# A change to a kernel

A Trainium2 kernel in raw Bass. Each change is traced through the code before it is run; then its result is given, and at the end why.

## The inputs

The reference program's inputs, by name, type and shape:

~~~text
r_item_emb_d128: float32 [2048, 128]
r_item_id: int32 [2048]
r_likes_level: int32 [2048]
r_views_level: int32 [2048]
r_item_seq: int32 [2048, 50]
L0_rec_item_table: float32 [91718, 128]
L0_rec_cate_table: float32 [11, 128]
L0_rec_mm_w: float32 [128, 128]
L0_rec_mm_b: float32 [128]
L0_rec_mm_ln_g: float32 [128]
L0_rec_mm_ln_b: float32 [128]
L0_rec_aw1: float32 [512, 64]
L0_rec_ab1: float32 [64]
L0_rec_aw2: float32 [64, 1]
L0_rec_ab2: float32 [1]
L0_rec_se_w1: float32 [5, 2]
L0_rec_se_b1: float32 [2]
L0_rec_se_w2: float32 [2, 5]
L0_rec_se_b2: float32 [5]
L0_rec_bil_W: float32 [4, 128, 128]
L0_rec_cross_K: float32 [2, 1920, 1920]
L0_rec_cross_bias: float32 [2, 1920]
L0_rec_w1: float32 [1920, 512]
L0_rec_b1: float32 [512]
L0_rec_ln1g: float32 [512]
L0_rec_ln1b: float32 [512]
L0_rec_w2: float32 [512, 256]
L0_rec_b2: float32 [256]
L0_rec_ln2g: float32 [256]
L0_rec_ln2b: float32 [256]
L0_rec_w3: float32 [256, 1]
L0_rec_b3: float32 [1]
~~~

## The kernel

This version passes the check below. Parts that the changes do not touch are left out, as marked.

~~~python
from contextlib import ExitStack
import concourse.bass as bass
from concourse import mybir
ALU = mybir.AluOpType
ACT = mybir.ActivationFunctionType
AX = mybir.AxisListType
F32 = mybir.dt.float32
F32R = mybir.dt.float32r
I32 = mybir.dt.int32
P = 128
EMB = 128
SEQ = 50
HID = 64
# ... lines 14 to 19 stand in the diff
NB = TPC * P
GRP = 10
SUB = 5
NG = SEQ // GRP
KG = 5
UNITS = FEATS // KG
H1 = 512
H2 = 256
# ... lines 28 to 33 stand in the diff
MASKED = -1.0e9
DMA = 16
ROWS = {}
_at = 0
for _name, _n in (("mm_b", EMB), ("mm_g", EMB), ("mm_lb", EMB), ("ab1", HID), ("aw2", HID), ("b1", H1),
                  ("b2", H2), ("se_w1", 2 * FIELDS), ("se_b1", 2), ("se_w2", 2 * FIELDS), ("se_b2", FIELDS),
# ... lines 40 to 50 left out
BLOCKS = 2 * FEATS * UNITS
STREAM = BLOCKS + FEATS
STEPS = 2 * FEATS
# ... lines 54 to 60 left out
        self.layer, self.n = (None, None) if chunk is None else divmod(k, FEATS)
# ... lines 62 to 65 left out
def make_plan():
# ... lines 67 to 74 left out
    for c in range(1, CHUNKS):
        at = open_steps + STEPS * (c - 1)
        where += [[at + k for k in ks] for ks in GROUP_STEPS[TILES[c]]]
    for t, ks in enumerate(where):
        for g, k in enumerate(ks):
            plan[k].grp = plan[k + 1].open = plan[k + 2].summed = (t, g)
        s, last = ks[0], ks[-1]
        plan[s - 3].aim = plan[s - 2].swing = plan[s - 1].share = plan[s].neg = t
        plan[max(s - 5, 0)].fetch = t
        plan[last + 2].fold = plan[last + 3].gate = plan[last + 4].lift = plan[last + 5].pair = t
# ... lines 85 to 103 stand in the diff
def build(nc, idx_d, table_d, cate_d, embT_d, rows_d, cols_d, mmw_d, aw1_d, bil_d, kx_d, w1_d, w2_d, out_d, ntiles):
    assert sum(TILES) == ntiles
# ... lines 106 to 111 stand in the diff
            return ctx.enter_context(nc.semaphore(name))
        dnn_d = nc.dram_tensor("dnn_scratch", (FEATS, P, ntiles, P), F32, kind="Internal").ap()
        img_d = nc.dram_tensor("img_scratch", (ntiles, P, EMB), F32, kind="Internal").ap()
        xps = ps("xps", [P, BANKS + 1, 512])
        FCB = BANKS
        mps = xps[:, FCB, :]
        aps = ps("aps", [P, 2 * 512])
        tps = aps[:, 0:SUB * P]
        gps = aps[:, SUB * P:(SUB + 1) * P]
# ... lines 121 to 133 stand in the diff
        teT = sb("teT", [P, 2, SUB * P])
        hidT = teT[:, 0, :]
        idx_all = sb("idx_all", [P, ntiles, SEQ + 3], I32)
        S = sb("S", [P, SBUFS, FIELDS, EMB])
# ... lines 138 to 148 left out
        cb = tiny[:, 0:2]
# ... lines 150 to 164 left out
        dn = sb("dn", [P, TPC * H1 // P, P])
# ... lines 166 to 180 left out
        bil = sb("bil", [P, 4, EMB])
# ... lines 182 to 191 left out
        def col(name, k, n=1):
            a, _ = COLS[name]
            return cols[:, a + k:a + k + n]
# ... lines 195 to 210 left out
        raw_landed = [sem(f"raw_landed{i}") for i in range(RING)]
        raw_free = sem("raw_free")
        split_free = sem("split_free")
# ... lines 214 to 226 stand in the diff
        tp_ready = sem("tp_ready")
        tp_free = sem("tp_free")
# ... lines 229 to 236 left out
        sum_done = sem("sum_done")
        scaled = sem("scaled")
# ... lines 239 to 253 left out
        dn_full = sem("dn_full")
# ... lines 255 to 263 left out
        res_ready = sem("res_ready")
        out_stored = sem("out_stored")
# ... lines 266 to 277 stand in the diff
            return e[:, g * GRP + 2 * s + u, :]
        block = ctx.enter_context(nc.Block())
        @block.sync
        def _(sp):
            sp.dma_start(idx_all[:], idx_d).then_inc(idx_in, DMA)
            sp.dma_start(dn[:].rearrange("p f b -> p (f b)"), embT_d).then_inc(img_in, DMA)
            sp.dma_start(mmw, mmw_d).then_inc(img_in, DMA)
            sp.dma_start(img_rows.rearrange("p q n -> p (q n)"), rows_d[:, 0:IMG_ROWS]).then_inc(img_in, DMA)
            sp.dma_start(rows[:], rows_d[:, IMG_ROWS:NROWS]).then_inc(consts_in, DMA)
            sp.dma_start(cols[:], cols_d).then_inc(consts_in, DMA)
# ... lines 288 to 306 stand in the diff
        @block.gpsimd
        def _(pool):
# ... lines 309 to 312 left out
            pool.wait_ge(idx_in, DMA)
            def gather(dst, table, t, s, landed):
                nc.gpsimd.indirect_dma_start(
                    out=dst, out_offset=None, in_=table,
                    in_offset=bass.IndirectOffsetOnAxis(ap=idx_all[:, t, s:s + 1], axis=0),
                ).then_inc(landed, DMA)
# ... lines 319 to 334 left out
        def _(pe):
            mm = nc.tensor.matmul
            def images():
                pe.wait_ge(img_in, 3 * DMA)
                for t in range(ntiles):
                    last = mm(xps[:, t // 4, (t % 4) * P:(t % 4 + 1) * P], dn[:, t, :], mmw, start=True, stop=True)
                last.then_inc(img_mm, 1)
            def transposes(t, g, u, swing=False):
                if u == 0:
                    pe.wait_ge(e_landed[g], (t + 1) * (DMA * GRP))
                pe.wait_ge(tp_free, 1).then_inc(tp_free, -1)
                for s in range(SUB):
                    last = nc.tensor.transpose(tps[:, s * P:(s + 1) * P], e_sub(g, u, s), ident[:])
                if swing:
                    pe.wait_ge(tgt_ready, 1).then_inc(tgt_ready, -1)
                    last = nc.tensor.transpose(gps, tgt[:], ident[:])
                last.then_inc(tp_ready, 1)
# ... lines 352 to 355 left out
            def hidden():
                pe.wait_ge(te_ready, 2).then_inc(te_ready, -2)
                pe.wait_ge(hps_free, 1).then_inc(hps_free, -1)
                for a, b in ((0, 512), (512, SUB * P)):
                    for u in range(2):
                        last = mm(hsum[u * HID:(u + 1) * HID, a:b], A12[:], eT[:, u, a:b], start=True, stop=False)
                    if b == SUB * P:
                        last.then_inc(eT_free, 2)
                    for u in range(2):
                        last = mm(hsum[u * HID:(u + 1) * HID, a:b], A3[:], teT[:, u, a:b], start=False, stop=True)
                last.then_inc(h_ready, 1)
            def score():
                pe.wait_ge(hid_ready, 1).then_inc(hid_ready, -1)
                for s in range(SUB):
                    last = mm(hscore[:, 2 * s:2 * s + 2], hidT[:, s * P:(s + 1) * P], col("aw2h", 0, 2), start=True, stop=True)
                last.then_inc(score_ready, 1)
            def head_share(t):
# ... lines 373 to 375 left out
                mm(mps[:, P:2 * P], A02[:], tT[:, par, :], start=True, stop=True)
                mm(mps[:, 2 * P:2 * P + 1], tT[:, par, :], avec[:], start=True, stop=True).then_inc(m_ready, 1)
            def tail_turn(t):
                pe.wait_ge(se_ready, 1).then_inc(se_ready, -1)
                pe.wait_ge(tp_free, 1).then_inc(tp_free, -1)
# ... lines 381 to 393 stand in the diff
                if kg == 0:
                    pe.wait_ge(bank_free, 1).then_inc(bank_free, -1)
                pe.wait_ge(w_ready, 1).then_inc(w_ready, -1)
                for i in range(KG):
                    k = kg * KG + i
                    if n == 0:
                        pe.wait_ge(x_ready, 1).then_inc(x_ready, -1)
                    wh, wl = Wh[:, kg, i * P:(i + 1) * P], Wl[:, kg, i * P:(i + 1) * P]
                    m0 = mm(out, wh, Xh[:, k, 0:nb], start=(k == 0), stop=False)
# ... lines 403 to 415 stand in the diff
                    pe.wait_ge(x_ready, 1).then_inc(x_ready, -1)
                    s = k % RING
                    for b in tiles:
                        if k == 0 and b < BANKS:
                            pe.wait_ge(bank_free, 1).then_inc(bank_free, -1)
                        elif k == 0:
                            pe.wait_ge(bank4_free, 1).then_inc(bank4_free, -1)
                        out = xps[:, b, :]
                        xh, xl = X0h[:, k, b * P:(b + 1) * P], X0l[:, k, b * P:(b + 1) * P]
                        m0 = mm(out, xh, Wh[:, s, 0:H1], start=(k == 0), stop=False)
# ... lines 426 to 436 stand in the diff
            def fc_turn1(j, bank=FCB):
                pe.wait_ge(h1n_ready, 1).then_inc(h1n_ready, -1)
                if bank == FCB:
                    pe.wait_ge(bank4_free, 1).then_inc(bank4_free, -1)
                for k in range(H1 // P):
                    last = nc.tensor.transpose(xps[:, bank, k * P:(k + 1) * P], h1[:, j, k * P:(k + 1) * P], ident[:])
                last.then_inc(fT_ready, 1)
            def fc_w2(j, bank=FCB):
# ... lines 445 to 447 left out
                for k in range(H1 // P):
                    last = mm(xps[:, bank, 0:H2], h1_T(j)[:, k, :], w2[:, k, :], start=(k == 0), stop=(k == H1 // P - 1))
                last.then_inc(fmm_ready, 1)
            def fc_turn2(pair, bank=FCB):
# ... lines 452 to 454 left out
                for k in range(H2 // P):
                    for i in range(2):
                        at = (2 * k + i) * P
                        last = nc.tensor.transpose(xps[:, bank, at:at + P], h2(2 * pair + i)[:, k * P:(k + 1) * P], ident[:])
                last.then_inc(fT_ready, 1)
            def fc_w3(T):
                pe.wait_ge(g_ready, T // 2).then_inc(g_ready, -(T // 2))
                pe.wait_ge(bank4_free, 1).then_inc(bank4_free, -1)
                for j in range(T):
                    for k in range(H2 // P):
                        last = mm(mps[:, j:j + 1], g2T(j // 2, k)[:, j % 2, :], col("w3", k), start=(k == 0),
                                  stop=(k == H2 // P - 1))
                last.then_inc(fmm_ready, 1)
            def opening_step(p):
# ... lines 469 to 476 left out
                if p.grp:
                    transposes(*p.grp, 1, p.swing is not None)
                elif p.swing is not None:
                    head_turn()
# ... lines 481 to 487 stand in the diff
                if T and 2 <= k < T + 2:
                    fc_turn1(k - 2)
                if T and k == T + 3:
                    fc_turn2(0)
                if p.lift is not None:
                    tail_turn(p.lift)
# ... lines 494 to 500 left out
                if p.grp:
                    transposes(*p.grp, 1, p.swing is not None)
                elif p.swing is not None:
# ... lines 504 to 506 left out
                products(p.chunk, p.layer, p.n, 2)
                if T and 2 <= k < T + 2:
                    fc_w2(k - 2)
                if T > 2 and k == T + 3:
                    fc_turn2(1)
# ... lines 512 to 518 stand in the diff
            for p in opening:
                if p.lift == 0:
                    pe.wait_ge(late_in, 2 * DMA)
                opening_step(p)
            for c in range(CHUNKS):
# ... lines 524 to 526 left out
            T = TILES[-1]
# ... lines 528 to 537 left out
            nc.tensor.transpose(xps[0:ntiles, FCB, 0:P], probs[:, :], ident[:]).then_inc(probsT_ready, 1)
        @block.scalar
        def _(act):
            af = nc.scalar.activation
            def done(ins):
                link(act, act_done, ins)
            def images():
                act.wait_ge(img_var, 1).then_inc(img_var, -1)
                af(img_sd, img_mv[:, :, 1], ACT.Sqrt, bias=eps[:]).then_inc(img_sd_ready, 1)
                act.wait_ge(img_norm, 1).then_inc(img_norm, -1)
                flat = dn[:].rearrange("p t n -> p (t n)")
                af(flat, flat, ACT.Gelu).then_inc(img_gelu, 1)
                act.wait_ge(img_gelu, 1).then_inc(img_gelu, -1)
                act.dma_start(img_d.rearrange("t p n -> p t n"), dn[:]).then_inc(img_stored, DMA)
                act.wait_ge(img_stored, DMA)
            def head_fetch(t):
                b = t % SBUFS
                act.dma_start(S[:, b, 3, :], img_d[t]).then_inc(img_landed[b], DMA)
# ... lines 556 to 569 left out
            def exps(g):
# ... lines 571 to 573 left out
                done(af(pw[:], sc[:, g, :], ACT.Exp, bias=nmax[:, g:g + 1], accum_out=gsum[:, g:g + 1]))
                act.sem_inc(p_ready, 1)
            def weigh(g, part):
                for s in part:
                    x = e[:, g * GRP + s, :]
                    last = af(x, x, ACT.Copy, scale=pw[:, s:s + 1])
                if s == GRP - 1:
                    last.then_inc(weighed, 1)
            def tail_gate():
# ... lines 583 to 615 stand in the diff
            def fc_sd(T):
                act.wait_ge(fvar_ready, 1).then_inc(fvar_ready, -1)
                af(fsd[:, 0:T], fmv[:, 0:T, 1], ACT.Sqrt, bias=eps[:]).then_inc(fsd_ready, 1)
            def fc_gelu1(j, bank=FCB):
                act.wait_ge(fT_ready, 1).then_inc(fT_ready, -1)
                for k in range(H1 // P):
                    last = af(h1_T(j)[:, k, :], xps[:, bank, k * P:(k + 1) * P], ACT.Gelu, scale=col("g1", k), bias=col("lb1", k))
                done(last)
# ... lines 624 to 626 left out
            def fc_gelu2(pair, bank=FCB):
                act.wait_ge(fT_ready, 1).then_inc(fT_ready, -1)
                for k in range(H2 // P):
                    last = af(g2T(pair, k), xps[:, bank, 2 * k * P:2 * (k + 1) * P].rearrange("p (t b) -> p t b", t=2),
                              ACT.Gelu, scale=col("g2", k), bias=col("lb2", k))
                done(last)
                if bank == FCB:
# ... lines 634 to 641 stand in the diff
                if p.summed:
                    weigh(p.summed[1], range(WEIGH_SPLIT, GRP))
                if p.gate is not None:
                    tail_gate()
                if p.lift is not None:
                    tail_copy(p.lift)
                if p.grp:
                    copy_eT(0)
# ... lines 650 to 663 stand in the diff
                    head_fetch(p.fetch)
                if T > 2 and k == T + 4:
# ... lines 666 to 668 left out
                if p.layer and p.n == 0:
                    x_hi(c, 0, FEATS - 1)
                if p.gate is not None:
# ... lines 672 to 688 left out
                if p.n:
                    x_hi(c, p.layer, p.n - 1)
# ... lines 691 to 695 left out
            def w1_stage(c):
                for k in range(FEATS):
# ... lines 698 to 704 stand in the diff
            act.sem_inc(eT_free, 2)
            act.wait_ge(consts_ok, 1).then_inc(consts_ok, -1)
# ... lines 707 to 715 stand in the diff
                w1_stage(c)
            T = TILES[-1]
# ... lines 718 to 724 left out
            af(probs[:], logits[:], ACT.Exp, scale=-1.0).then_inc(lexp_ready, 1)
        @block.vector
        def _(dve):
            v = nc.vector
            def done(ins):
                link(dve, dve_done, ins)
            def images():
# ... lines 732 to 736 left out
                for t in range(ntiles):
                    last = v.bn_stats(img_stats[:, t, :], dn[:, t, :])
                done(last)
                for t in range(ntiles):
                    last = v.bn_aggr(img_mv[:, t, :], img_stats[:, t, :])
                last.then_inc(img_var, 1)
                dve.wait_ge(img_sd_ready, 1).then_inc(img_sd_ready, -1)
                done(v.reciprocal(img_sd, img_sd))
                for t in range(ntiles):
                    last = v.tensor_scalar(dn[:, t, :], dn[:, t, :], img_mv[:, t, 0:1], img_sd[:, t:t + 1],
# ... lines 747 to 749 left out
                v.tensor_tensor(dn[:], dn[:], wide(2), ALU.add).then_inc(img_norm, 1)
            def head_aim(t):
                par, b = t % 2, t % SBUFS
                dve.wait_ge(img_landed[b], (t // SBUFS + 1) * DMA)
                dve.wait_ge(feat_landed[b], (t // SBUFS + 1) * (3 * DMA))
# ... lines 755 to 764 left out
            def times_target(t, u):
                par = t % 2
                dve.wait_ge(eT_ready, 1).then_inc(eT_ready, -1)
                v.tensor_tensor(teT[:, u, :].rearrange("p (s b) -> p s b", s=SUB), eT[:, u, :].rearrange("p (s b) -> p s b", s=SUB),
                                tT[:, par:par + 1, :].to_broadcast([P, SUB, P]), ALU.mult).then_inc(te_ready, 1)
# ... lines 770 to 774 left out
            def softmax_max(t, g):
# ... lines 776 to 784 left out
                v.tensor_scalar(nmax[:, g:g + 1], gmax[:], -1.0, before, ALU.mult, ALU.min).then_inc(sc_ready, 1)
# ... lines 786 to 794 left out
            def history_sum(g, out, a, b, n):
                at = g * GRP
                x = e[:, at + a:at + a + n, :]
                v.tensor_tensor(x if out is None else out, x if out is None else e[:, at + a, :],
                                e[:, at + b:at + b + n, :] if out is None else e[:, at + b, :], ALU.add).then_inc(hist_done, 1)
# ... lines 800 to 819 left out
            def tail_fold(t):
# ... lines 821 to 831 left out
                done(v.tensor_tensor(se10[:].rearrange("p (f j) -> p f j", j=2),
                                     se2[:].rearrange("p (o j) -> p o j", o=1).to_broadcast([P, FIELDS, 2]), w2v, ALU.mult))
                done(v.tensor_reduce(g5[:], se10[:].rearrange("p (f j) -> p f j", j=2), AX.X, ALU.add))
                done(v.tensor_tensor(g5[:], g5[:], row("se_b2"), ALU.add))
                dve.sem_inc(gate_ready, 1)
            def tail_gate_apply(t):
                b = t % SBUFS
                dve.wait_ge(gexp_ready, 1).then_inc(gexp_ready, -1)
                done(v.tensor_scalar(g5[:], g5[:], 1.0, None, ALU.add))
                done(v.reciprocal(g5[:], g5[:]))
# ... lines 842 to 866 stand in the diff
            def w_out():
                dve.wait_ge(lo_done, 1).then_inc(lo_done, -1)
                dve.sem_inc(w_ready, 1)
                dve.sem_inc(raw_free, 1)
            def r_lo(c, k):
                rs = raw_slot["r", c, k]
                dve.wait_ge(hi_done, 1).then_inc(hi_done, -1)
                done(v.tensor_tensor(X0l[:, k, 0:span(c)], raw[:, rs, 0:span(c)], X0h[:, k, 0:span(c)].bitcast(F32), ALU.subtract))
# ... lines 875 to 907 stand in the diff
                done(v.bn_aggr(fmv[:, j, :], fstats[:]))
# ... lines 909 to 911 left out
            def fc_norm(j, x):
                return v.tensor_scalar(x, x, fmv[:, j, 0:1], frstd[:, j:j + 1], ALU.subtract, ALU.mult)
# ... lines 914 to 931 left out
            def h1_bias(b):
                done(v.tensor_tensor(h1[:, b, :], xps[:, b, :], row("b1"), ALU.add))
                dve.sem_inc(bank_free if b < BANKS else bank4_free, 1)
            def h1_rest(c):
                dve.wait_ge(mm_done, 1).then_inc(mm_done, -1)
                for b in range(1, TILES[c]):
                    h1_bias(b)
                if TILES[c] < BANKS:
                    dve.sem_inc(bank_free, BANKS - TILES[c])
            def opening_step(p):
                if p.neg is not None:
                    head_neg(p.neg)
                if p.summed:
                    history(*p.summed)
# ... lines 946 to 952 stand in the diff
                    times_target(p.grp[0], 0)
                    times_target(p.grp[0], 1)
                if p.gate is not None:
                    tail_gate_apply(p.gate)
                if p.fold is not None:
# ... lines 958 to 969 stand in the diff
                    x_sum(c, prev[2])
# ... lines 971 to 977 left out
                if p.neg is not None:
# ... lines 979 to 989 left out
                unit_out(c, 3 * k + 1)
# ... lines 991 to 997 stand in the diff
                    times_target(p.grp[0], 0)
# ... lines 999 to 1004 left out
                if p.gate is not None:
# ... lines 1006 to 1022 left out
            def w1_stage(c):
                for k in range(FEATS):
                    if k == 0:
                        x_sum(c, FEATS - 1)
                        x_scale(c, 1, FEATS - 1)
                        x_end(c, 1, FEATS - 1)
                    if k == FEATS - 1:
                        dve.wait_ge(mm_done, 1).then_inc(mm_done, -1)
                        h1_bias(0)
                    unit(c, BLOCKS + k)
# ... lines 1033 to 1039 stand in the diff
            dve.sem_inc(bank4_free, 1)
            dve.sem_inc(hps_free, 1)
            done(v.memset(eps[:], EPS))
            dve.wait_ge(consts_in, (NCONST - 1) * DMA)
            done(v.tensor_tensor(A02[:, 0:HID], aw1[:, 0, :], aw1[:, 2, :], ALU.add))
            done(v.tensor_copy(A02[:, HID:2 * HID], A02[:, 0:HID]))
            part = xnew[:, 4 * HID:5 * HID]
            done(v.tensor_tensor(part, A02[:, 0:HID], row("aw2"), ALU.mult))
            done(v.tensor_reduce(avec[:], part, AX.X, ALU.add))
            done(v.tensor_tensor(part, row("ab1"), row("aw2"), ALU.mult))
            done(v.tensor_reduce(aconst[:], part, AX.X, ALU.add))
            done(v.tensor_tensor(aconst[:], aconst[:], row("ab2"), ALU.add))
            done(v.tensor_copy(A3[:], aw1[:, 3, :]))
            done(v.tensor_tensor(A12[:], aw1[:, 1, :], aw1[:, 2, :], ALU.subtract))
            done(v.tensor_scalar(col("cb", 0, FEATS), col("cb", 0, FEATS), 1.0, None, ALU.add))
            dve.sem_inc(consts_ok, 2)
            dve.wait_ge(idx_in, DMA)
# ... lines 1057 to 1066 stand in the diff
                    step(p)
                w1_stage(c)
            c, T = CHUNKS - 1, TILES[-1]
            fc_stats(0, h1[:, 0, :])
            dve.wait_ge(mm_done, 1).then_inc(mm_done, -1)
# ... lines 1072 to 1074 left out
            if T < BANKS:
                dve.sem_inc(bank_free, BANKS - T)
# ... lines 1077 to 1092 left out
def kernel(**inputs):
# ... lines 1094 to 1125 left out
    for name, a in host.items():
        a = np.ascontiguousarray(a)
        arrays[f"in_{name}"] = a
        args.append(nc.dram_tensor(f"in_{name}", a.shape, mybir.dt.from_np(a.dtype), kind="ExternalInput").ap())
# ... lines 1130 to 1133 left out
~~~

## The check

Each version is built for the chip and then run in the instruction-level simulator with its race detector on. The run must end, and the outputs must be finite and agree with the reference within bounds. A version can fail by a data race, a semaphore race, a deadlock, NaN or inf, wrong values, a read of memory that it has not written, or a refusal by the build. The simulator fills memory that was never written with NaN and refuses most reads of bytes that still belong to an earlier tile. The race detector takes semaphore waits and drains, with what follows from them, as order. Queue order serves between TensorE's matmuls and transposes, except in the row-tile case below; on another engine it does not order a compute instruction's write after an earlier compute instruction's read, whatever the distance. It also counts as data races, when nothing orders them, two engines on one PSUM bank and 32-partition quadrant, reads included; two matmuls from different row tiles of one tiling mode into one bank and quadrant; and two Pool instructions in which different Q7 cores both read or both write the same 16 partitions, the cores being counted from each operand's start partition. A wait on an engine's compute instruction covers its earlier compute instructions. Most reads of SBUF or PSUM bytes last written under another tensor's name are refused, padding included.

## Change 1, to the kernel above

~~~diff
--- before.py
+++ after.py
@@ -14,6 +14,7 @@
 FIELDS = 5
 FEATS = FIELDS + FIELDS * (FIELDS - 1) // 2
 TILES = (2, 4, 4, 4, 2)
+PLAIN = (0, 4)
 CHUNKS = len(TILES)
 BASE = tuple(sum(TILES[:c]) for c in range(CHUNKS))
 TPC = max(TILES)
@@ -28,6 +29,7 @@
 RING = 3
 SBUFS = 3
 BANKS = 3
+FSLOTS = 6
 EPS = 1e-5
 WEIGH_SPLIT = 4
 LEAST = -3.0e38
@@ -85,19 +87,40 @@
         if t >= SBUFS:
             assert max(s - 5, 0) > where[t - SBUFS][-1] + 4
     return plan[:open_steps], [plan[open_steps + STEPS * c:open_steps + STEPS * (c + 1)] for c in range(CHUNKS)]
+def next_rows(c, k):
+    n = c + 1
+    if n == CHUNKS:
+        return []
+    if n in PLAIN:
+        return [("x", n, k // KG - 1)] if k and k % KG == 0 else []
+    items = [("w", n, k - (FEATS - 2))] if k >= FEATS - 2 else []
+    if k:
+        items.append(("r", n, k - 1))
+    if k == FEATS - 1:
+        items.append(("r", n, k))
+    return items
 def load_order():
-    order = [("w", 0), ("w", 1)]
+    order = []
     for c in range(CHUNKS):
-        if c:
-            order.append(("r", c, FEATS - 1))
         for b in range(STREAM):
-            w = c * STREAM + b
-            if w + 2 < CHUNKS * STREAM:
-                order.append(("w", w + 2))
-            k = b - BLOCKS
-            if k > 0 and c + 1 < CHUNKS:
-                order.append(("r", c + 1, k - 1))
+            if c in PLAIN:
+                order.append(("f", c, b))
+                if c and b == 4:
+                    order.append(("x", c, UNITS - 1))
+                k = b - BLOCKS - FSLOTS + 1
+            else:
+                if b + 2 < STREAM:
+                    order.append(("w", c, b + 2))
+                k = b - BLOCKS
+            if k >= 0:
+                order += next_rows(c, k)
+        if c in PLAIN:
+            for k in range(FEATS - FSLOTS + 1, FEATS):
+                order += next_rows(c, k)
     return order
+def ahead(c, b):
+    c, b = (c, b + 2) if b + 2 < STREAM else (c + 1, b + 2 - STREAM)
+    return None if c == CHUNKS or c in PLAIN else (c, b)
 def link(eng, sem, ins):
     ins.then_inc(sem, 1)
     eng.wait_ge(sem, 1).then_inc(sem, -1)
@@ -106,6 +129,11 @@
     with ExitStack() as ctx:
         def sb(name, shape, dt=F32):
             return ctx.enter_context(nc.sbuf_tensor(name, shape, dt))
+        def sb_twice(name, shape):
+            at = -(-nc.sbuf_base // 32) * 32
+            rounded = sb(name, shape, F32R)
+            assert nc.sbuf_base == at + 4 * shape[1] * shape[2]
+            return rounded, nc.alloc_sbuf_tensor_at(name + "f", shape, F32, offset=at)
         def ps(name, shape):
             return ctx.enter_context(nc.psum_tensor(name, shape, F32))
         def sem(name):
@@ -121,13 +149,13 @@
         hps = ps("hps", [P, 2 * 512])
         hsum = hps[:, 0:SUB * P]
         hscore = hps[:, SUB * P:SUB * P + GRP]
-        X0h = sb("X0h", [P, FEATS, NB], F32R)
+        X0h, X0f = sb_twice("X0h", [P, FEATS, NB])
         X0l = sb("X0l", [P, FEATS, NB], F32R)
-        X1h = sb("X1h", [P, FEATS, NB], F32R)
+        X1h, X1f = sb_twice("X1h", [P, FEATS, NB])
         X1l = sb("X1l", [P, FEATS, NB], F32R)
         raw = sb("raw", [P, RING, KG * P])
-        Wh = sb("Wh", [P, RING, KG * P], F32R)
-        Wl = sb("Wl", [P, RING, KG * P], F32R)
+        Wh, Whf = sb_twice("Wh", [P, RING, KG * P])
+        Wl, Wlf = sb_twice("Wl", [P, RING, KG * P])
         xnew = sb("xnew", [P, NB])
         e = sb("e", [P, NG * GRP, EMB])
         eT = sb("eT", [P, 2, SUB * P])
@@ -214,13 +242,15 @@
         hi_done = sem("hi_done")
         w_ready = sem("w_ready")
         x_ready = sem("x_ready")
+        x_landed = [sem(f"x_landed{u}") for u in range(UNITS)]
+        f_landed = [sem(f"f_landed{i}") for i in range(FSLOTS + RING)]
+        f_free = sem("f_free")
         x0_free = sem("x0_free")
         bank_free = sem("bank_free")
         mm_done = sem("mm_done")
         xnew_ready = sem("xnew_ready")
         xhi_done = sem("xhi_done")
         dnn_stored = sem("dnn_stored")
-        dn_free = sem("dn_free")
         feat_landed = [sem(f"feat_landed{i}") for i in range(SBUFS)]
         e_landed = [sem(f"e_landed{i}") for i in range(NG)]
         S_free = sem("S_free")
@@ -266,12 +296,28 @@
         NCONST = 4
         opening, chunks = make_plan()
         order = load_order()
-        raw_slot = {item: i % RING for i, item in enumerate(order)}
-        TOTAL = CHUNKS * STREAM
-        def width(w):
-            return KG * P if w % STREAM < BLOCKS else H1
-        def split_slot(w):
-            return w % RING
+        ring = [item for item in order if item[0] in "wr" or (item[0] == "f" and item[1] and item[2] < RING)]
+        raw_slot = {item: i % RING for i, item in enumerate(ring)}
+        def width(b):
+            return KG * P if b < BLOCKS else H1
+        def split_slot(b):
+            return b % RING
+        def plain_slot(c, b):
+            if c == 0:
+                return (b + FSLOTS // 2) % FSLOTS
+            at = b % (FSLOTS + RING)
+            return FSLOTS + raw_slot["f", c, at] if at < RING else at - RING
+        def plain_block(c, b):
+            i = plain_slot(c, b)
+            if i >= FSLOTS:
+                return raw[:, i - FSLOTS, :]
+            return (Wlf if i % 2 else Whf)[:, i // 2, :]
+        def plain_x(layer, k, a, b):
+            return (X1f if layer else X0f)[:, k, a:b]
+        def tail_out(t, a, b):
+            if t < TILES[0]:
+                return X0f[:, a:b, t * P:(t + 1) * P]
+            return dn[:, a:b, :]
         def span(c):
             return TILES[c] * P
         def e_sub(g, u, s):
@@ -288,19 +334,35 @@
             sp.dma_start(aw1, aw1_d.rearrange("(q p) n -> p q n", p=P)).then_inc(consts_in, DMA)
             sp.dma_start(bil[:], bil_d.rearrange("i d e -> d i e")).then_inc(late_in, DMA)
             sp.dma_start(w2[:], w2_d.rearrange("(k p) n -> p k n", p=P)).then_inc(late_in, DMA)
-            for item in order:
-                slot = raw_slot[item]
-                sp.wait_ge(raw_free, 1).then_inc(raw_free, -1)
-                if item[0] == "w":
-                    c, b = divmod(item[1], STREAM)
-                    src = kx_d[b] if b < BLOCKS else w1_d[(b - BLOCKS) * P:(b - BLOCKS + 1) * P, :]
-                    sp.dma_start(raw[:, slot, 0:width(item[1])], src).then_inc(raw_landed[slot], DMA)
+            for kind, c, i in order:
+                src = None
+                if kind in "wf":
+                    src = kx_d[i] if i < BLOCKS else w1_d[(i - BLOCKS) * P:(i - BLOCKS + 1) * P, :]
+                if kind == "w":
+                    slot = raw_slot["w", c, i]
+                    sp.wait_ge(raw_free, 1).then_inc(raw_free, -1)
+                    sp.dma_start(raw[:, slot, 0:width(i)], src).then_inc(raw_landed[slot], DMA)
+                elif kind == "f":
+                    if c and i < RING:
+                        sp.wait_ge(raw_free, 1).then_inc(raw_free, -1)
+                    elif c or i >= FSLOTS:
+                        sp.wait_ge(f_free, 1).then_inc(f_free, -1)
+                    sp.dma_start(plain_block(c, i)[:, 0:width(i)], src).then_inc(f_landed[plain_slot(c, i)], DMA)
+                elif kind == "r":
+                    slot = raw_slot["r", c, i]
+                    sp.wait_ge(raw_free, 1).then_inc(raw_free, -1)
+                    if i == 0:
+                        sp.wait_ge(dnn_stored, DMA * (BASE[c] + TILES[c] - TILES[0]))
+                    src = dnn_d[i, :, BASE[c]:BASE[c] + TILES[c], :].rearrange("p t b -> p (t b)")
+                    sp.dma_start(raw[:, slot, 0:span(c)], src).then_inc(raw_landed[slot], DMA)
                 else:
-                    c, k = item[1:]
-                    if k == 0:
+                    if i == 0:
                         sp.wait_ge(dnn_stored, DMA * (BASE[c] + TILES[c] - TILES[0]))
-                    src = dnn_d[k, :, BASE[c]:BASE[c] + TILES[c], :].rearrange("p t b -> p (t b)")
-                    sp.dma_start(raw[:, slot, 0:span(c)], src).then_inc(raw_landed[slot], DMA)
+                    sp.wait_ge(x0_free, 1).then_inc(x0_free, -1)
+                    dst = X0f[:, i * KG:(i + 1) * KG, 0:span(c)].rearrange("p k (t b) -> p k t b", b=P)
+                    for k in range(KG):
+                        src = dnn_d[i * KG + k, :, BASE[c]:BASE[c] + TILES[c], :]
+                        sp.dma_start(dst[:, k], src).then_inc(x_landed[i], DMA)
             sp.wait_ge(res_ready, 1).then_inc(res_ready, -1)
             sp.dma_start(out_d, tgt[0:ntiles, :]).then_inc(out_stored, DMA)
             sp.wait_ge(out_stored, DMA)
@@ -381,13 +443,61 @@
                 for f in range(FIELDS):
                     last = nc.tensor.transpose(tps[:, f * P:(f + 1) * P], S[:, t % SBUFS, f, :], ident[:])
                 last.then_inc(tp_ready, 1)
-            def tail_bilinear():
+            def tail_bilinear(t):
                 pe.wait_ge(seT_ready, 1).then_inc(seT_ready, -1)
                 pe.wait_ge(bank4_free, 1).then_inc(bank4_free, -1)
                 for i in range(4):
-                    last = mm(mps[:, i * P:(i + 1) * P], bil[:, i, :], dn[:, i, :], start=True, stop=True)
+                    last = mm(mps[:, i * P:(i + 1) * P], bil[:, i, :], tail_out(t, i, i + 1)[:, 0, :], start=True, stop=True)
                 last.then_inc(m_ready, 1)
+            def plain_products(c, layer, n, kg):
+                nb, b = span(c), (layer * FEATS + n) * UNITS + kg
+                out = xps[:, n % BANKS, 0:nb]
+                if kg == 0:
+                    pe.wait_ge(bank_free, 1).then_inc(bank_free, -1)
+                pe.wait_ge(f_landed[plain_slot(c, b)], DMA).then_inc(f_landed[plain_slot(c, b)], -DMA)
+                rows_in = c and layer == 0
+                if rows_in and n == 0:
+                    pe.wait_ge(x_landed[kg], KG * DMA)
+                w = plain_block(c, b)
+                for i in range(KG):
+                    k = kg * KG + i
+                    if n == 0 and not rows_in:
+                        pe.wait_ge(x_ready, 1).then_inc(x_ready, -1)
+                    last = mm(out, w[:, i * P:(i + 1) * P], plain_x(layer, k, 0, nb), start=(k == 0), stop=(k == FEATS - 1))
+                    if i == 0:
+                        plain_freed(last, c, b - 1)
+                if kg == UNITS - 1:
+                    last.then_inc(mm_done, 1)
+            def plain_freed(ins, c, b):
+                if b >= 0 and b + (FSLOTS + RING if c else FSLOTS) < STREAM:
+                    ins.then_inc(f_free, 1)
+            def plain_w1(c):
+                T = TILES[c]
+                assert T <= BANKS
+                for k in range(FEATS):
+                    b = BLOCKS + k
+                    pe.wait_ge(f_landed[plain_slot(c, b)], DMA).then_inc(f_landed[plain_slot(c, b)], -DMA)
+                    pe.wait_ge(x_ready, 1).then_inc(x_ready, -1)
+                    for j in range(T):
+                        if k == 0:
+                            pe.wait_ge(bank_free, 1).then_inc(bank_free, -1)
+                        last = mm(xps[:, j, :], plain_x(0, k, j * P, (j + 1) * P), plain_block(c, b)[:, 0:H1],
+                                  start=(k == 0), stop=(k == FEATS - 1))
+                        if j == 0:
+                            plain_freed(last, c, b - 1)
+                            if c + 1 < CHUNKS and b in (STREAM - 4, STREAM - 2):
+                                last.then_inc(split_free, 1)
+                            if k == FEATS - 1:
+                                last.then_inc(mm_done, 1)
+                        if j == T - 1 and c + 1 < CHUNKS and k + 1 < FEATS:
+                            last.then_inc(x0_free, 1)
+                last.then_inc(mm_done, 1)
+                for j in range(T, BANKS):
+                    pe.wait_ge(bank_free, 1).then_inc(bank_free, -1)
             def products(c, layer, n, kg):
+                if c in PLAIN:
+                    return plain_products(c, layer, n, kg)
+                b = (layer * FEATS + n) * UNITS + kg
                 Xh, Xl = (X0h, X0l) if layer == 0 else (X1h, X1l)
                 nb = span(c)
                 out = xps[:, n % BANKS, 0:nb]
@@ -403,13 +513,17 @@
                     m1 = mm(out, wh, Xl[:, k, 0:nb], start=False, stop=False)
                     m2 = mm(out, wl, Xh[:, k, 0:nb], start=False, stop=(k == FEATS - 1))
                     if i == 0:
-                        m0.then_inc(split_free, 1)
+                        if ahead(c, b):
+                            m0.then_inc(split_free, 1)
                         if c and layer == 0 and n == 0 and kg == 0:
                             m1.then_inc(x0_free, 1)
                 if kg == UNITS - 1:
                     m2.then_inc(mm_done, 1)
             def w1_products(c):
+                if c in PLAIN:
+                    return plain_w1(c)
                 T = TILES[c]
+                plain_next = c + 1 in PLAIN
                 tiles = [b for b in (0, 1, 3, 2) if b < T]
                 for k in range(FEATS):
                     pe.wait_ge(w_ready, 1).then_inc(w_ready, -1)
@@ -426,11 +540,16 @@
                         m1 = mm(out, xh, Wl[:, s, 0:H1], start=False, stop=False)
                         m2 = mm(out, xl, Wh[:, s, 0:H1], start=False, stop=(k == FEATS - 1))
                         if b == 0:
-                            m0.then_inc(split_free, 1)
-                            if c + 1 < CHUNKS and k:
+                            if ahead(c, BLOCKS + k):
+                                m0.then_inc(split_free, 1)
+                            elif plain_next:
+                                m0.then_inc(f_free, 2)
+                            if k and (k % KG == 0 or not plain_next):
                                 m1.then_inc(x0_free, 1)
                             if k == FEATS - 1:
                                 m2.then_inc(mm_done, 1)
+                if plain_next:
+                    m1.then_inc(x0_free, 1)
                 m2.then_inc(mm_done, 1)
                 for b in range(T, BANKS):
                     pe.wait_ge(bank_free, 1).then_inc(bank_free, -1)
@@ -481,7 +600,7 @@
                 if p.share is not None:
                     head_share(p.share)
                 if p.lift is not None:
-                    tail_bilinear()
+                    tail_bilinear(p.lift)
             def step(p):
                 T, k = p.fc, p.k
                 products(p.chunk, p.layer, p.n, 0)
@@ -512,7 +631,7 @@
                 if p.share is not None:
                     head_share(p.share)
                 if p.lift is not None:
-                    tail_bilinear()
+                    tail_bilinear(p.lift)
             images()
             pe.wait_ge(ident_ok, 1)
             pe.wait_ge(consts_ok, 1)
@@ -583,33 +702,29 @@
                 act.wait_ge(gate_ready, 1).then_inc(gate_ready, -1)
                 af(g5[:], g5[:], ACT.Exp, scale=-1.0).then_inc(gexp_ready, 1)
             def tail_copy(t):
-                if 0 < t <= TILES[0]:
-                    act.wait_ge(dn_free, 1).then_inc(dn_free, -1)
-                elif t:
+                if t > TILES[0]:
                     act.wait_ge(dnn_stored, DMA * (t - TILES[0]))
                 act.wait_ge(tp_ready, 1).then_inc(tp_ready, -1)
-                done(af(dn[:, 0:FIELDS, :].rearrange("p s b -> p (s b)"), tps, ACT.Copy))
+                done(af(tail_out(t, 0, FIELDS), tps.rearrange("p (s b) -> p s b", b=P), ACT.Copy))
                 act.sem_inc(tp_free, 1)
                 act.sem_inc(S_free, 1)
                 act.sem_inc(seT_ready, 1)
             def tail_store(t):
                 act.wait_ge(dn_full, 1).then_inc(dn_full, -1)
                 act.dma_start(dnn_d[:, :, t, :].rearrange("f p b -> p f b"), dn[:, 0:FEATS, :]).then_inc(dnn_stored, DMA)
-            def tail_hi(j):
-                act.wait_ge(dn_full, 1).then_inc(dn_full, -1)
-                af(X0h[:, :, j * P:(j + 1) * P], dn[:, 0:FEATS, :], ACT.Copy).then_inc(hi_done, 1)
-            def w_hi(w):
-                rs, n = raw_slot["w", w], width(w)
+            def w_hi(c, b):
+                rs, n = raw_slot["w", c, b], width(b)
                 act.wait_ge(raw_landed[rs], DMA).then_inc(raw_landed[rs], -DMA)
-                if w > 1:
-                    act.wait_ge(split_free, 1).then_inc(split_free, -1)
-                af(Wh[:, split_slot(w), 0:n], raw[:, rs, 0:n], ACT.Copy).then_inc(hi_done, 1)
+                act.wait_ge(split_free, 1).then_inc(split_free, -1)
+                af(Wh[:, split_slot(b), 0:n], raw[:, rs, 0:n], ACT.Copy).then_inc(hi_done, 1)
             def r_hi(c, k):
                 rs = raw_slot["r", c, k]
                 act.wait_ge(raw_landed[rs], DMA).then_inc(raw_landed[rs], -DMA)
                 act.wait_ge(x0_free, 1).then_inc(x0_free, -1)
                 af(X0h[:, k, 0:span(c)], raw[:, rs, 0:span(c)], ACT.Copy).then_inc(hi_done, 1)
             def x_hi(c, layer, n):
+                if c in PLAIN:
+                    return
                 act.wait_ge(xnew_ready, 1).then_inc(xnew_ready, -1)
                 Xh = X1h if layer == 0 else X0h
                 af(Xh[:, n, 0:span(c)], xnew[:, 0:span(c)], ACT.Copy).then_inc(xhi_done, 1)
@@ -634,8 +749,8 @@
                     act.sem_inc(bank4_free, 1)
                 act.sem_inc(g_ready, 1)
             def unit(c, b):
-                if c * STREAM + b + 2 < TOTAL:
-                    w_hi(c * STREAM + b + 2)
+                if ahead(c, b):
+                    w_hi(*ahead(c, b))
             def opening_step(p):
                 if p.fetch is not None:
                     head_fetch(p.fetch)
@@ -650,14 +765,12 @@
                     copy_eT(1, p.swing)
                 elif p.swing is not None:
                     copy_tT(p.swing)
-                if p.pair is not None:
-                    tail_hi(p.pair)
                 if p.open:
                     exps(p.open[1])
                     weigh(p.open[1], range(0, WEIGH_SPLIT))
             def step(p):
                 c, k, T = p.chunk, p.k, p.fc
-                if c and k == 0:
+                if c and c not in PLAIN and k == 0:
                     r_hi(c, FEATS - 1)
                 unit(c, 3 * k)
                 if p.fetch is not None:
@@ -698,7 +811,7 @@
                     unit(c, BLOCKS + k)
                     if k == 0:
                         x_hi(c, 1, FEATS - 1)
-                    if c + 1 < CHUNKS and k:
+                    if c + 1 < CHUNKS and c + 1 not in PLAIN and k:
                         r_hi(c + 1, k - 1)
             act.sem_inc(S_free, SBUFS)
             act.sem_inc(tp_free, 1)
@@ -707,9 +820,6 @@
             images()
             for p in opening:
                 opening_step(p)
-                if p.k == 6:
-                    w_hi(0)
-                    w_hi(1)
             for c in range(CHUNKS):
                 for p in chunks[c]:
                     step(p)
@@ -842,25 +952,21 @@
                 done(v.tensor_tensor(S[:, b, :, :], S[:, b, :, :],
                                      g5[:].rearrange("p (f o) -> p f o", o=1).to_broadcast([P, FIELDS, EMB]), ALU.mult))
                 dve.sem_inc(se_ready, 1)
-            def tail_pairs():
+            def tail_pairs(t):
                 dve.wait_ge(m_ready, 1).then_inc(m_ready, -1)
                 at = FIELDS
                 for i in range(4):
                     n = FIELDS - 1 - i
-                    v.tensor_tensor(dn[:, at:at + n, :], dn[:, i + 1:FIELDS, :],
+                    v.tensor_tensor(tail_out(t, at, at + n), tail_out(t, i + 1, FIELDS),
                                     mps[:, i * P:(i + 1) * P].rearrange("p (o b) -> p o b", o=1).to_broadcast([P, n, P]),
                                     ALU.mult).then_inc(dve_done, 1)
                     at += n
                 dve.wait_ge(dve_done, 4).then_inc(dve_done, -4)
                 dve.sem_inc(bank4_free, 1)
-                dve.sem_inc(dn_full, 1)
-            def tail_lo(j):
-                dve.wait_ge(hi_done, 1).then_inc(hi_done, -1)
-                hi = X0h[:, :, j * P:(j + 1) * P].bitcast(F32)
-                done(v.tensor_tensor(X0l[:, :, j * P:(j + 1) * P], dn[:, 0:FEATS, :], hi, ALU.subtract))
-                dve.sem_inc(dn_free, 1)
-            def w_lo(w):
-                rs, slot, n = raw_slot["w", w], split_slot(w), width(w)
+                if t >= TILES[0]:
+                    dve.sem_inc(dn_full, 1)
+            def w_lo(c, b):
+                rs, slot, n = raw_slot["w", c, b], split_slot(b), width(b)
                 dve.wait_ge(hi_done, 1).then_inc(hi_done, -1)
                 v.tensor_tensor(Wl[:, slot, 0:n], raw[:, rs, 0:n], Wh[:, slot, 0:n].bitcast(F32),
                                 ALU.subtract).then_inc(lo_done, 1)
@@ -875,33 +981,46 @@
                 dve.sem_inc(x_ready, 1)
                 dve.sem_inc(raw_free, 1)
             def x_sum(c, n):
+                if c in PLAIN:
+                    return
                 nb = span(c)
                 v.tensor_tensor(xnew[:, 0:nb], X0h[:, n, 0:nb].bitcast(F32), X0l[:, n, 0:nb].bitcast(F32), ALU.add).then_inc(sum_done, 1)
             def x_scale(c, layer, n):
                 nb = span(c)
-                dve.wait_ge(sum_done, 1).then_inc(sum_done, -1)
+                if c in PLAIN:
+                    out, x0 = xnew[:, 0:nb] if layer else plain_x(1, n, 0, nb), plain_x(0, n, 0, nb)
+                else:
+                    out, x0 = xnew[:, 0:nb], xnew[:, 0:nb]
+                    dve.wait_ge(sum_done, 1).then_inc(sum_done, -1)
                 dve.wait_ge(mm_done, 1).then_inc(mm_done, -1)
-                v.scalar_tensor_tensor(out=xnew[:, 0:nb], in0=xps[:, n % BANKS, 0:nb], scalar=col("cb", layer * FEATS + n),
-                                       in1=xnew[:, 0:nb], op0=ALU.add, op1=ALU.mult).then_inc(scaled, 1)
+                v.scalar_tensor_tensor(out=out, in0=xps[:, n % BANKS, 0:nb], scalar=col("cb", layer * FEATS + n),
+                                       in1=x0, op0=ALU.add, op1=ALU.mult).then_inc(scaled, 1)
             def x_end(c, layer, n):
                 nb = span(c)
                 dve.wait_ge(scaled, 1).then_inc(scaled, -1)
                 dve.sem_inc(bank_free, 1)
+                if c in PLAIN:
+                    if layer == 1:
+                        done(v.tensor_tensor(plain_x(0, n, 0, nb), xnew[:, 0:nb], plain_x(1, n, 0, nb), ALU.add))
+                    dve.sem_inc(x_ready, 1)
+                    return
                 if layer == 1:
                     done(v.tensor_tensor(xnew[:, 0:nb], xnew[:, 0:nb], X1h[:, n, 0:nb].bitcast(F32), ALU.add))
                     done(v.tensor_tensor(xnew[:, 0:nb], xnew[:, 0:nb], X1l[:, n, 0:nb].bitcast(F32), ALU.add))
                 dve.sem_inc(xnew_ready, 1)
             def x_lo(c, layer, n):
+                if c in PLAIN:
+                    return
                 nb = span(c)
                 Xh, Xl = (X1h, X1l) if layer == 0 else (X0h, X0l)
                 dve.wait_ge(xhi_done, 1).then_inc(xhi_done, -1)
                 done(v.tensor_tensor(Xl[:, n, 0:nb], xnew[:, 0:nb], Xh[:, n, 0:nb].bitcast(F32), ALU.subtract))
                 dve.sem_inc(x_ready, 1)
             def unit(c, b):
-                if c * STREAM + b + 2 < TOTAL:
-                    w_lo(c * STREAM + b + 2)
+                if ahead(c, b):
+                    w_lo(*ahead(c, b))
             def unit_out(c, b):
-                if c * STREAM + b + 2 < TOTAL:
+                if ahead(c, b):
                     w_out()
             def fc_stats(j, x):
                 done(v.bn_stats(fstats[:], x))
@@ -946,7 +1065,7 @@
                 if p.open:
                     hidden_max(p.open[0])
                 if p.pair is not None:
-                    tail_pairs()
+                    tail_pairs(p.pair)
                 if p.open:
                     softmax_max(*p.open)
                 if p.grp:
@@ -958,12 +1077,10 @@
                     tail_fold(p.fold)
                 if p.aim is not None:
                     head_aim(p.aim)
-                if p.pair is not None:
-                    tail_lo(p.pair)
             def step(p):
                 c, k, T = p.chunk, p.k, p.fc
                 prev = (c, p.layer, p.n - 1) if p.n else (c, 0, FEATS - 1) if p.layer else None
-                if c and k == 0:
+                if c and c not in PLAIN and k == 0:
                     r_lo(c, FEATS - 1)
                 unit(c, 3 * k)
                 if prev:
@@ -991,7 +1108,7 @@
                 if p.layer and p.n == 0:
                     x_lo(*prev)
                 if p.pair is not None:
-                    tail_pairs()
+                    tail_pairs(p.pair)
                 if p.open:
                     softmax_max(*p.open)
                 if p.grp:
@@ -1033,7 +1150,7 @@
                     unit_out(c, BLOCKS + k)
                     if k == 0:
                         x_lo(c, 1, FEATS - 1)
-                    if c + 1 < CHUNKS and k:
+                    if c + 1 < CHUNKS and c + 1 not in PLAIN and k:
                         r_lo(c + 1, k - 1)
             dve.sem_inc(raw_free, RING)
             dve.sem_inc(bank_free, BANKS)
@@ -1057,10 +1174,6 @@
             images()
             for p in opening:
                 opening_step(p)
-                if p.k == 6:
-                    for w in range(2):
-                        w_lo(w)
-                        w_out()
             dve.sem_inc(x_ready, FEATS)
             for c in range(CHUNKS):
                 for p in chunks[c]:
~~~

### Trace

1. The hunks, in order.
 - `PLAIN = (0, 4)` and `FSLOTS = 6` are new. `next_rows` and `load_order` rebuild the SP load order, and `ahead` is new.
 - `sb_twice` gives X0h, X1h, Wh and Wl a second F32 name over the same bytes.
 - Semaphores `x_landed` (3), `f_landed` (9) and `f_free` are new. `dn_free` goes.
 - `plain_slot`, `plain_block`, `plain_x` and `tail_out` map plain operands.
 - The SP loop takes four kinds: w, f, r, x.
 - PE gains `plain_products`, `plain_freed` and `plain_w1`. `products` and `w1_products` change their `split_free`, `f_free` and `x0_free` increments.
 - ACT and DVE lose `tail_hi`/`tail_lo`. Their w and r helpers, `x_hi`, `x_sum` and `x_lo` skip plain chunks, `x_scale` and `x_end` get a plain branch, and `tail_copy`/`tail_pairs` write through `tail_out`.

2. Constants. FEATS = 5 + 10 = 15, UNITS = 3, BLOCKS = 2*15*3 = 90, STREAM = 105. Chunks 0 and 4 hold 2 tiles, so span = 256. Chunks 1 to 3 hold 4 tiles.

3. Does the second name cause a read under the wrong tensor? In chunk 0, X0f is written by `tail_copy` and `tail_pairs` and read as X0f. X1f is written by `x_scale` (layer 0), and Whf/Wlf by SP. Chunks 1 to 3 write X0h, X1h, Wh and Wl in `r_hi`, `x_hi`, `w_hi` and `w_lo` before reading them under those names. Chunk 4 writes X0f and Whf/Wlf by DMA again, and X1f by `x_scale`. Every read follows a write under its own name. No SBUF bytes are added.

4. Operand legality. `plain_products` multiplies fp32 by fp32 with 256 columns. `plain_w1` uses 512 columns, which is one bank. The Trainium skill's PSUM page sets one bank, 512 fp32, as the limit for a matmul output. The DVE `scalar_tensor_tensor` reads one PSUM tensor and one SBUF tensor. These are legal.

5. Opening without `tail_hi`/`tail_lo`. Tiles 0 and 1 go straight to X0f columns 0:128 and 128:256. `tail_pairs` waits `dve_done` 4, and afterwards DVE adds `x_ready` 15. PE in chunk 0 consumes 15 in layer 0 n = 0, 15 in layer 1 n = 0, and 15 in W1. The sources are 15 + 15 + 15 from the opening and the two layers of `x_end`. Tile 2 is the first into dn, and ACT itself waited `img_stored`. Tile 3 waits `dnn_stored` 16. That closes.

6. Chunk 0 slots, `(b + 3) % 6`. Blocks 0 to 5 go to slots 3,4,5,0,1,2 without a wait, into fresh bytes. Loads 6 to 104 each wait `f_free`, which is 99 waits. `plain_freed` increments for freed blocks with b + 6 < 105, so 0 to 98, which is 99. Load 6 takes the increment on block 1's first matmul, after all of block 0. The count balances and the order holds.

7. Handover 0 to 1. Blocks 99 and 100 use slots 0 and 1 (W row 0); 101 and 102 use row 1; 103 and 104 use row 2. `split_free` fires at b = 101 (row 0 is finished) and b = 103 (row 1 is finished). ACT calls `w_hi(1,0)` at unit 103 and `w_hi(1,1)` at unit 104. `w_hi(1,2)` takes the increment from chunk 1 block 0, after 104. The missing initial credit is therefore covered.

8. `x0_free` and raw ring at 0 to 1. `plain_w1` adds `x0_free` for k = 0..13, 14 in all, and chunk 1's first `m1` adds the 15th. `r_hi` takes 15. The ring order in the tail is w(1,0), r(1,12), w(1,1), r(1,13), r(1,14), then w(1,2), the same as the ACT order. This closes.

9. Handover 3 to 4, X0. The x loads take `x0_free` three times. `w1_products(3)` gives it at k = 5 and k = 10, then once on the final `m1`. The last `m1` is the final reader of X0h, since `m2` reads X0l. Each unit lands with five DMAs, and PE waits 80. The DVE read of X0f in `x_scale` follows `mm_done`, which follows all three waits. This is ordered.

10. Handover 3 to 4, weights. Loads f(4,0..2) each wait `raw_free`, and three credits come from `w_out` of the last w blocks. Every later load meets `elif c or i >= FSLOTS: sp.wait_ge(f_free, 1).then_inc(f_free, -1)`, so i = 3..104 makes 102 waits.

11. Who supplies 102? `elif plain_next: m0.then_inc(f_free, 2)` runs where `ahead(3, 90 + k)` is None. For k = 12, b + 2 = 104 < 105, so ahead is (3,104) and `split_free` is given instead. For k = 13 and k = 14 ahead is None, at b == 0 only, so 2 + 2 = 4. These credits stand for W rows 0 and 1. Row 2, held by block 104, has no `f_free`: the closing `if plain_next:` line gives only `x0_free`.

12. Does chunk 4 make up the difference? `plain_freed` requires `b + 9 < 105`, so freed blocks 0 to 95 give 96. The sum is 4 + 96 = 100, two below 102. Chunk 0 left nothing over (step 6). `f_free` is new, so every use of it is in the diff, and there is no initial increment.

13. Hand run of the shortage. Load b takes increment number b - 2. Loads 3 to 6 take chunk 3's four. Load 7 takes freed block 0, load 8 freed block 1, load 9 freed block 2, and a middle one, load 50, takes freed block 43. Each waits two blocks later than its slot needs, so no bytes are overwritten early. Rows for loads 7 and 8 (Whf/Wlf row 2) are also past chunk 3's block 104. Load 102 takes increment 100, from freed block 95. Load 103 wants number 101, which no instruction issues.

14. Consequence. SP stops before f(4,103). PE reaches `plain_w1(4)` k = 13, waits `f_landed` for slot 103 % 9 = 4, at - 3 = 1, and never gets 16. ACT and DVE then wait on the last products, and `res_ready` never comes.

15. Could something fail earlier? `f_landed` is decremented by PE before the matmul that credits the next load into that slot, so its increments are ordered. `xnew` and X1f in plain `x_scale`/`x_end` are guarded by `scaled`, `done` and `mm_done`. No earlier fault appears in the printed lines.

16. Weighing: the credit shortage is arithmetic and holds on every schedule, while the races examined close. The forecast is a stall in chunk 4's last W1 blocks, SP on `f_free` and PE on `f_landed`.

Verdict before the run: it deadlocks (chance of passing: 3 in 100).

### Result

The version deadlocked.

~~~text
DeadlockException: Deadlock detected!
simulate(): machine quiescent with 5 timeline(s) still parked — deadlock:
  Core 0: SP is stuck at I-1217 (EventSemaphore, just before kernel.py:350): f_free (Sem138) is 0 and must be >= 1. Everything found on this core that adds to it has run; PE I-13186 (Matmult, kernel.py:484) is the last in program order.
  Core 0: PE is stuck at I-13212 (EventSemaphore, just before kernel.py:484): f_landed1 (Sem130) is 0 and must be >= 16. SP I-1218 (DMACopy, kernel.py:350) would add 16, but comes 1 instruction after I-1217, where SP is stuck.
  Core 0: PL is stuck at I-24106 (EventSemaphore, just after kernel.py:377): barrier_Pool_Activation_PE_DVE_SP_gather (Sem96) is 0 and must be >= 4. ACT I-24097 (Drain, just after kernel.py:835) would add 1, but comes 31 instructions after I-17087, where ACT is stuck; 3 more instructions would add to it.
  Core 0: ACT is stuck at I-17087 (EventSemaphore, just before kernel.py:733): fvar_ready (Sem173) is 0 and must be >= 1. DVE I-24050 (EventSemaphore, just before kernel.py:1030) would add 1, but comes 17 instructions after I-24033, where DVE is stuck; 1 more instruction would add to it.
  Core 0: DVE is stuck at I-24033 (EventSemaphore, just before kernel.py:1052): mm_done (Sem141) is 0 and must be >= 1. PE I-13218 (Matmult, kernel.py:484) would add 1, but comes 6 instructions after I-13212, where PE is stuck; 1 more instruction would add to it.
~~~

## Trying a fix

Steps 10 to 13 found this fault: 102 waits against 100 increments. SP I-1217 is load 103's wait on `f_free`, and PE I-13212 waits `f_landed1`, which SP I-1218 would raise. The repair supplies two credits for W row 2, once block 104 has been read.

~~~diff
--- before.py
+++ after.py
@@ -470,5 +470,7 @@
                     last.then_inc(mm_done, 1)
             def plain_freed(ins, c, b):
-                if b >= 0 and b + (FSLOTS + RING if c else FSLOTS) < STREAM:
+                if c and b < 0:
+                    ins.then_inc(f_free, 2)
+                elif b >= 0 and b + (FSLOTS + RING if c else FSLOTS) < STREAM:
                     ins.then_inc(f_free, 1)
             def plain_w1(c):
~~~

Chunk 4's first matmul follows every read of row 2, so loads 7 and 8 may take its two credits, and load b from 9 on takes freed block b - 9: 6 + 96 = 102. That matmul needs only loads SP issues before load 7, so no cycle arises, and it carries no other increment. Chunk 0 is untouched. The remaining risk is a fault hidden in the final blocks or in the output values. Chance of passing: 88 in 100.

The patched version passed the check.

The run confirms that two more credits let the version finish within bounds; it does not show what a chip does, as the patched version was not run there. The patch cures the fault without surplus order: the matmul that carries the credits is the first after row 2's last read, and no overlap or part of the change is given up. Chunk 0 fills its slots without credits, so no other handover needs this.

## Why change 1 failed

The rule is the code's own arithmetic: a load that waits for a credit needs one increment for the slot it overwrites, and none is issued for the row that block 104 held. Before the change, `split_free` handed each weight row over on the next block's first matmul, across chunk borders as well, so row 2 had its credit. A chip would hang too, since no instruction ever supplies the missing credits (not run).

The trace in hindsight. The forecast was right. Steps 10 to 12 decided it, and steps 13 and 14 named the load and the slot where the run stopped.

One slip, in step 13: "Each waits two blocks later than its slot needs". Loads 3 to 6 are not late. Load 7 takes the credit on block 1's first matmul, though its slot is free from block 0's, so it is one block late; load 8 and later ones are two late. The finding does not rest on this, and in the patched version the lag is gone.

The first result confirms that no race or refusal stopped the run before chunk 4's W1 blocks; the patched version's pass shows that the shortage hid no further fault.

To carry over. When a load stream changes from one buffering scheme to another, count the waits on each new credit semaphore over the whole chunk against every increment. Check that each slot the old scheme last held is handed over, the last one included.
